# A change to a kernel

A Trainium2 kernel in raw Bass. Each change is traced through the code before it is run; then its result is given, and at the end why.

## The inputs

The reference program's inputs, by name, type and shape:

~~~text
x: float32 [16, 64, 512]
ctx_4096: float32 [16, 64, 512]
pos_BxS2: int32 [16, 64]
mask_BxSxS2_ik0: int32 [16, 64, 64]
mask_1x1xSxS2_ff0: float32 [1, 1, 64, 64]
g_xattn: float32 [2]
g_ffn: float32 [2]
L0_xattn_Wq: float32 [512, 4096]
L0_xattn_Wk: float32 [512, 1024]
L0_xattn_Wv: float32 [512, 1024]
L0_xattn_Wo: float32 [4096, 512]
L0_ffn_gate_w: float32 [16, 512]
L0_ffn_u: float32 [896, 512]
L0_ffn_g: float32 [896, 512]
L0_ffn_d: float32 [512, 896]
L1_xattn_Wq: float32 [4096, 512]
L1_xattn_Wk: float32 [1024, 512]
L1_xattn_Wv: float32 [1024, 512]
L1_xattn_Wo: float32 [512, 4096]
L1_xattn_q_norm_w: float32 [128]
L1_xattn_k_norm_w: float32 [128]
L1_ffn_A: float32 [4, 16, 512]
L1_ffn_B: float32 [4, 512, 16]
L1_ffn_Wr: float32 [4, 512]
~~~

## The kernel

This version passes the check below. Parts that the changes do not touch are left out, as marked.

~~~python
from contextlib import ExitStack
import concourse.bass as bass
import numpy as np
from concourse import mybir
P = 128
B, S, E = 16, 64, 512
T = B * S
NT = T // P
KC = E // P
H, G, D = 32, 8, 128
J = H // G
GB = 4
NB = G // GB
BW = GB * D
HALF = T // 2
PAIRS = NT // 2
JS = J * S
SC = PAIRS * JS
QB = 32
NQ = SC // QB
MAX_POS, THETA = 512, 10000.0
NX, INTER = 16, 56
FI = NX * INTER
FT = FI // P
FH = FI // 2
# ... lines 26 to 28 left out
LM = LX * LR
# ... lines 30 to 32 left out
Q_SCALE = float(1.0 / np.sqrt(D))
# ... lines 34 to 42 left out
def rope_constants():
    inv = np.float32(1.0) / np.float32(THETA) ** (np.arange(0, D, 2, dtype=np.float32) / np.float32(D))
# ... lines 45 to 47 left out
def build(nc, x, ctx_t, pos, mask0, mask1, gate_in, wq0, wq1, wk0, wk1, wv0, wv1, wo0, wo1, up_t, rglu_t, down_t,
# ... lines 49 to 62 left out
    with stack:
# ... lines 64 to 73 left out
        (cos_q, sin_q, ident, ones, gates_in, gates, eps_ln, eps_rms, zero_b, ln_buf, ln_stats_sb, ln_mv,
         ln_sd_sb, ln_rs_sb) = alloc(
            stack, ("cos_q", [P, T], F32), ("sin_q", [P, T], F32), ("ident", [P, P], F32), ("ones", [P, P], F32),
# ... lines 77 to 79 left out
        mask_i, = alloc(stack, ("mask_i", [P, 2, PAIRS, 2, QB], I32))
        mask1_sb, qk_in, qk_w, _ = alloc(stack, ("mask1_sb", [P, 2, QB], F32), ("qk_in", [P, 2], F32), ("qk_w", [P, 1], F32),
# ... lines 82 to 88 left out
        with ExitStack() as a:
            wq_raw, wq_hi, wq_lo = alloc(a, ("wq_raw", [P, KC, J * D], F32), ("wq_hi", [P, KC, J * D], FR), ("wq_lo", [P, KC, J * D], FR))
# ... lines 91 to 94 left out
        with ExitStack() as a:
            _, l_lg, l_top, l_rep, l_ex, l_sum, l_rec, l_m, mT = alloc(
                a, ("pad_lora", [P, KC, J * D], F32), ("l_lg", [P, NT, 8], F32), ("l_top", [P, NT, 8], F32), ("l_rep", [P, NT, 8], F32),
# ... lines 98 to 100 left out
        with ExitStack() as here:
# ... lines 102 to 111 left out
            with ExitStack() as a:
                rope_rows, = alloc(a, ("rope_rows", [P, NT, 2 * D], F32))
# ... lines 114 to 129 left out
        with ExitStack() as here:
# ... lines 131 to 133 left out
            pT, p_hi, p_lo, v_hi, v_lo = alloc(
                here, ("pT", [P, SC], F32), ("p_hi", [P, SC], FR), ("p_lo", [P, SC], FR), ("v_hi", [P, NT, D], FR), ("v_lo", [P, NT, D], FR))
            with ExitStack() as a:
                wo_last_b0, = alloc(a, ("wo_last_b0", [P, 2, E], FR))
            r_t, r_s, r_q, r_pad, s_sb, p_sb = alloc(
                here, ("r_t", [P, SC // 2], F32), ("r_s", [P, NQ], F32),
                ("r_q", [P, NQ], F32), ("r_pad", [P, SC // 2 - 2 * NQ], F32), ("s_sb", [P, SC], F32), ("p_sb", [P, SC], F32))
            kT, qT = alloc(here, ("kT", [P, 2, HALF], F32), ("qT", [P, 2, J, HALF], F32))
            with ExitStack() as a:
                q_t1, q_t2 = alloc(a, ("q_t1", [P, 2, HALF], F32), ("q_t2", [P, 2, HALF], F32))
            q_sq, _ = alloc(here, ("q_sq", [P, J, HALF], F32), ("pad_router", [P, 2 * KC * NX], F32))
# ... lines 145 to 161 left out
        for per_unit, names in ((1, "scored s_turned s_masked mx_part s_max s_shifted p_exp sm_part sm_all p_rec "
                                    "p_normed p_turned p_hi p_lo"),
                                (J, "q_done q_rot o_done o_hi o_lo y_done y_added")):
# ... lines 165 to 193 left out
        def ln_sd(act, c, h, parts=HALVES):
            act.wait_ge(*c("moments", parts[h][1]))
            own = slice(*parts[h])
            nc.scalar.activation(ln_sd_sb[:, own], ln_mv[:, own, 1], ACT.Sqrt, bias=eps_ln[:, 0:1]).then_inc(c["sd"], 1)
        def ln_rs(dve, c, h, parts=HALVES):
            dve.wait_ge(*c("sd", h + 1))
            own = slice(*parts[h])
            nc.vector.reciprocal(ln_rs_sb[:, own], ln_sd_sb[:, own]).then_inc(c["rs"], 1)
        def ln_rs_act(act, c, h, parts=HALVES):
            act.wait_ge(*c("moments", parts[h][1]))
            own = slice(*parts[h])
# ... lines 205 to 241 left out
        def prep_sync(sp):
            c = prep
            for k in range(KC):
                sp.dma_start(kw_raw[0][:, k, :], wv0[0, :, k, :]).then_inc(kv[f"first{k}"], 16)
                sp.dma_start(c_raw[:, k, 0:HALF], ctx_t[0, k]).then_inc(c[f"ctx{k}"], 16)
            for k in range(KC):
                sp.dma_start(c_raw[:, k, HALF:T], ctx_t[1, k]).then_inc(c[f"ctx{KC + k}"], 16)
# ... lines 249 to 253 left out
        def prep_pool(pool):
            c = prep
            nc.gpsimd.memset(ones[:, :], 1.0).then_inc(c["ones"], 1)
# ... lines 257 to 259 left out
            nc.gpsimd.memset(eps_rms[:, :], D * EPS).then_inc(c["consts"], 1)
# ... lines 261 to 269 left out
        def prep_dve(dve):
# ... lines 271 to 276 left out
            nc.vector.tensor_tensor(pos_f[:, :], pos_f[:, :], pos_t[:, :], ALU.add).then_inc(c["pos_ok"], 1)
# ... lines 278 to 281 left out
            for m in range(2 * KC):
# ... lines 283 to 290 left out
                own = slice(half * HALF, (half + 1) * HALF)
                nc.vector.tensor_tensor(cT_lo[:, k, own], c_raw[:, k, own], cT_hi[:, k, own].bitcast(F32), ALU.subtract).then_inc(c["ctx_lo"], 1)
        def prep_act(act):
# ... lines 294 to 297 left out
            for m in range(2 * KC):
# ... lines 299 to 303 left out
                own = slice(half * HALF, (half + 1) * HALF)
                if m == 0:
                    own = slice(2 * P, HALF)
                nc.scalar.activation(cT_hi[:, k, own], c_raw[:, k, own], ACT.Copy).then_inc(c["ctx_hi"], 1)
        def tables_pe(pe, h):
# ... lines 309 to 313 left out
            for kind in range(2):
                for t in range(PAIRS):
                    last = nc.tensor.transpose(ps_b[2 + kind][:, t * P:(t + 1) * P], rope_rows[:, h * PAIRS + t, kind * D:(kind + 1) * D], ident[:, :])
                last.then_inc(c["tables_t"], 1)
        def tables_act(act, h):
            for kind in range(2):
                act.wait_ge(prep["tables_t"], 2 * h + kind + 1)
                nc.scalar.activation((cos_q, sin_q)[kind][:, h * HALF:(h + 1) * HALF], ps_b[2 + kind][:, :], ACT.Copy).then_inc(prep["tables"], 1)
# ... lines 322 to 330 left out
        def kv_sync_spill(sp, n):
            c = kv
            kind, lay, cb = BLOCKS[n]
            own = slice(cb * GB, (cb + 1) * GB)
# ... lines 335 to 338 left out
            elif kind == "k":
                for half in range(2):
                    tok = slice(half * HALF, (half + 1) * HALF)
                    sp.wait_ge(c["k_staged1"], NT * cb + PAIRS * (half + 1))
                    sp.dma_start(kT_dram[1, own, :, tok].rearrange("g p t -> p g t"), kT_st[:, :, tok]).then_inc(c["k_spilled"], 16)
            else:
# ... lines 345 to 347 left out
                for st, dr in ((vs_hi, v_hi_dram), (vs_lo, v_lo_dram)):
                    for g in range(GB):
                        sp.dma_start(dr[lay, cb * GB + g, :, :].rearrange("p (i d) -> p i d", d=D), st[:, :, g * D:(g + 1) * D].bitcast(F32)).then_inc(c["v_spilled"], 16)
        LATE_PARTS = ((0, 4), (4, 6), (6, NT - 1), (NT - 1, NT))
        LATE_SPILLS = 16 * 2 * NT
        def kv_sync_late(sp, part):
# ... lines 354 to 359 left out
            for i in range(i0, i1):
                for st, dr in ((vs_hi, v_hi_dram), (vs_lo, v_lo_dram)):
                    sp.dma_start(dr[lay, cb * GB:(cb + 1) * GB, :, i * D:(i + 1) * D].rearrange("g p d -> p g d"),
                                 st[:, i, :].bitcast(F32).rearrange("p (g d) -> p g d", d=D)).then_inc(c["v_late"], 16)
        def kv_sync(sp):
            for n in range(len(BLOCKS)):
# ... lines 366 to 368 left out
                elif n % 2 == 0:
# ... lines 370 to 380 left out
        def kv_keys_t(pe, cb, i):
# ... lines 382 to 385 left out
            for g in range(GB):
                last = nc.tensor.transpose(ps_b[2 + i % 2][:, g * P:(g + 1) * P], k_t1[:, i % 2, g * D:(g + 1) * D], ident[:, :])
# ... lines 388 to 400 left out
        def kv_late_tile(pe, i):
# ... lines 402 to 405 left out
            elif i < 6:
# ... lines 407 to 410 left out
        def kv_pe(pe):
            c = kv
            pe.wait_ge(prep["ones"], 1)
            for n in range(WARM):
                nc.tensor.matmul(ps_b[2][:, 0:P], ones[:, :], ones[:, :], start=True, stop=True)
            for k in range(KC):
                parts = (("hi", "hi"), ("hi", "lo"), ("lo", "hi"))
                for ctx_part, w_part in parts:
# ... lines 419 to 421 left out
                    elif w_part == "lo":
# ... lines 423 to 434 left out
            for n in range(LATE):
# ... lines 436 to 438 left out
                for i in range(NT) if n else range(4, NT):
# ... lines 440 to 442 left out
                    elif i >= 4:
                        kv_consumed(pe, n, i - 4)
                    elif n == 1:
# ... lines 446 to 449 left out
                    if (kind, lay) == ("k", 0):
                        g, half = divmod(i, 2)
                        own, col = slice(half * HALF, (half + 1) * HALF), slice(g * D, (g + 1) * D)
# ... lines 453 to 487 left out
        def kv_act(act):
# ... lines 489 to 496 left out
            def key_norm(cb, n, i):
# ... lines 498 to 502 left out
                nc.scalar.activation(k_ss[:, 1, :], k_ss[:, 0, :], ACT.Sqrt, bias=eps_ln[:, 0:1], scale=1.0 / D).then_inc(c["k_rms"], 1)
# ... lines 504 to 530 left out
        def kv_pool(pool):
# ... lines 532 to 537 left out
            for n in range(LATE):
                kind, lay, cb = BLOCKS[n]
                if (kind, lay) == ("k", 0):
                    for i in range(NT):
# ... lines 542 to 545 left out
                        nc.gpsimd.tensor_tensor(kT_st[:, g, half * HALF:(half + 1) * HALF], k_t1[:, i % 2, :], k_t2[:, i % 2, :],
                                                ALU.add).then_inc(c["k_staged0"], 1)
# ... lines 548 to 554 left out
        def kv_dve(dve):
            c = kv
            half_d = D // 2
            def rotate_key(cb, n, i):
                half = i % 2
                tok = slice(half * HALF, (half + 1) * HALF)
# ... lines 561 to 566 left out
                nc.vector.tensor_tensor(k_t1[:, i % 2, :], bank[:, :], cos_q[:, tok], ALU.mult).then_inc(c["k_cos"], 1)
                nc.vector.tensor_tensor(k_t2[0:half_d, i % 2, :], bank[half_d:D, :], sin_q[half_d:D, tok], ALU.mult).then_inc(c["k_cos"], 1)
                nc.vector.tensor_tensor(k_t2[half_d:D, i % 2, :], bank[0:half_d, :], sin_q[0:half_d, tok], ALU.mult).then_inc(c["k_read0"], 1)
            def normed_key(cb, n, i):
                dve.wait_ge(c["k_sq"], NT * cb + i + 1)
                nc.vector.tensor_reduce(k_ss[:, 0, :], k_sq[:, :].rearrange("p (g d) -> p g d", g=GB), AX, ALU.add).then_inc(c["k_ssq"], 1)
# ... lines 573 to 579 left out
                nc.vector.tensor_tensor(k_t1[:, i % 2, :].rearrange("p (g d) -> p g d", g=GB), kv_banks[i % 4].rearrange("p (g d) -> p g d", g=GB),
                                        wide(k_ss[:, 2, :], D), ALU.mult).then_inc(c["k_done1"], 1)
            for n in range(LATE):
# ... lines 583 to 585 left out
                for i in range(NT):
                    if kind == "v":
                        kv_values_lo(dve, n, i)
                    elif lay == 0:
# ... lines 590 to 610 left out
        def att_wq_high(act, lay, g, j):
# ... lines 612 to 615 left out
            nc.scalar.activation(wq_hi[:, :, j * D:(j + 1) * D], wq_raw[:, :, j * D:(j + 1) * D], ACT.Copy).then_inc(c["wq_hi"], 1)
        def att_wq_low(pool, lay, g, j):
            c = att[lay]
            pool.wait_ge(*c("wq_hi", 4 * g + j + 1))
            nc.gpsimd.tensor_tensor(wq_lo[:, :, j * D:(j + 1) * D], wq_raw[:, :, j * D:(j + 1) * D],
                                    wq_hi[:, :, j * D:(j + 1) * D].bitcast(F32), ALU.subtract).then_inc(c["wq_lo"], 1)
# ... lines 622 to 636 left out
        def att_mask(eng, lay, u, h):
# ... lines 638 to 648 left out
            eng.tensor_tensor(sc, sc, m, ALU.add).then_inc(c["s_masked"], 1)
        def att_shift(eng, lay, u):
            c = att[lay]
            eng.wait_ge(*c("s_max", u + 1))
            sc = s_sb.rearrange("p (n k) -> p n k", k=QB)
            eng.tensor_tensor(sc, sc, wide(mx_c[:, :], QB), ALU.subtract).then_inc(c["s_shifted"], 1)
        def att_normalise(eng, lay, u):
            c = att[lay]
            eng.wait_ge(*c("p_rec", u + 1))
            pr = p_sb.rearrange("p (n k) -> p n k", k=QB)
            eng.tensor_tensor(pr, pr, wide(p_rec[:, :], QB), ALU.mult).then_inc(c["p_normed"], 1)
# ... lines 660 to 663 left out
        def att_sync(sp, lay):
# ... lines 665 to 667 left out
            def load_k(g, h):
                sp.dma_start(kT[:, h, :], kT_dram[lay, g, :, h * HALF:(h + 1) * HALF]).then_inc(c[f"k_in{h}"], 16)
            def load_v(g):
                sp.dma_start(v_hi[:, :, :].bitcast(F32), v_hi_dram[lay, g].rearrange("p (i d) -> p i d", d=D)).then_inc(c["v_in"], 16)
                sp.dma_start(v_lo[:, :, :].bitcast(F32), v_lo_dram[lay, g].rearrange("p (i d) -> p i d", d=D)).then_inc(c["v_in"], 16)
# ... lines 673 to 699 left out
                att_wq_split(sp, lay, 1)
                att_load_wq(sp, lay, 1)
            sp.wait_ge(*c("scored", 1))
            load_k(1, 0)
            att_wq_split(sp, lay, 2)
            att_load_wq(sp, lay, 2)
            def steady(g, wq, k):
                wo_split(g)
                load_wo(g)
                sp.wait_ge(*c("scored", 2 * g))
                load_k(g, 1)
                if k:
                    sp.wait_ge(*c("scored", 2 * g + 1))
                    load_k(g + 1, 0)
                sp.wait_ge(*c("o_done", 8 * g))
                load_v(g)
                if wq:
                    att_wq_split(sp, lay, g + 2)
                    att_load_wq(sp, lay, g + 2)
            for g in range(1, G - 2):
                steady(g, True, True)
            steady(G - 2, False, True)
            steady(G - 1, False, False)
        LN_BESIDE = {0: (), 1: (0, 1), 2: (2, 3), 3: ()}
        def att_steps(eng, step):
            step(0, 0, True, False, False, False)
            step(0, 1, True, True, False, True)
            step(1, 0, True, True, True, False)
            step(1, 1, True, True, True, True)
            with eng.Fori(2, G - 1) as g:
                step(g, 0, True, True, True, False)
                step(g, 1, True, True, True, True)
            step(G - 1, 0, True, True, True, False)
            step(G - 1, 1, True, True, True, False)
        def wo_parts(lay, g, j):
            if not (isinstance(g, int) and g == G - 1):
                return wo_hi[:, j, :], wo_lo[:, j, :]
            hi = wo_last_a[:, j, :] if j < 2 else (wo_last_b0, wo_last_b1)[lay][:, j - 2, :]
            return hi, wo_last_lo[:, j, :]
        def query_bank(lay, h, j):
            return ps_q[(h + 1 + j) % 2 if lay else j % 2]
        def out_bank(u, t):
            late = isinstance(u, int) and u in (2 * G - 3, 2 * G - 2) and t == PAIRS - 1
# ... lines 743 to 748 stand in the diff
                u = 2 * g + h
                n = 4 * u + j
                if h == 0:
                    pe.wait_ge(*c("wq_hi", 4 * g + j + 1))
                    pe.wait_ge(*c("wq_lo", 4 * g + j + 1))
                if lay == 0:
                    if isinstance(g, int) and n < 2:
# ... lines 756 to 772 stand in the diff
                for k in range(4):
                    last = nc.tensor.matmul(sums_bank(h)[k * QB:(k + 1) * QB, :], ones[:, 0:QB], squares[:, k], start=True, stop=True)
# ... lines 775 to 780 stand in the diff
                elif lay:
                    pe.wait_ge(*lns[2]("lo", NT))
                for t in range(PAIRS):
                    for par in range(2):
                        b = (2 * t + par) * S
                        last = nc.tensor.matmul(ps_s[par * S:(par + 1) * S, t * JS:(t + 1) * JS], kT[:, h, b:b + S], qT[:, h, :, b:b + S],
                                                start=True, stop=True)
                last.then_inc(c["scored"], 1)
            def values(u, h, g):
                pe.wait_ge(*c("p_hi", u + 1))
                pe.wait_ge(*c("p_lo", u + 1))
                pe.wait_ge(*c("v_in", 32 * (g + 1)))
                closing = isinstance(u, int) and u >= 2 * G - 2
                if isinstance(u, int) and u == 0:
                    if lay == 0:
                        pe.wait_ge(kv["v_lo"], 2 * NT * NB)
                    else:
                        pe.wait_ge(lora["a_mean"], 1)
                elif not closing:
                    pe.wait_ge(*c("y_added", 4 * u))
                for half in range(2):
                    if closing:
                        pe.wait_ge(*c("y_added", 4 * u - 2 + half if u < 2 * G - 1 else 4 * u - 3 + 2 * half))
                    for tt in range(2):
                        t = 2 * half + tt
                        cols = slice(t * JS, (t + 1) * JS)
                        for n, (v_part, p_part) in enumerate(((v_hi, p_hi), (v_hi, p_lo), (v_lo, p_hi))):
                            for par in range(2):
                                rows = slice(par * S, (par + 1) * S)
                                last = nc.tensor.matmul(ps_b[2 * half + par][:, tt * JS:(tt + 1) * JS], v_part[rows, h * PAIRS + t, :],
                                                        p_part[rows, cols], start=n == 0, stop=n == 2)
                                if tt == 1 and n == 2:
                                    last.then_inc(c["o_done"], 1)
            def project_out(u, h, g, t):
                if t % 2 == 0:
                    pe.wait_ge(*c("o_hi", 4 * u + t + 2))
                    pe.wait_ge(*c("o_lo", 4 * u + t + 2))
                if t == 0 and h == 0:
                    pe.wait_ge(*c("wo_hi", 4 * g + 4))
                    pe.wait_ge(*c("wo_lo", 4 * g + 4))
                for j in range(J):
                    hi, lo = wo_parts(lay, g, j)
                    last = three(out_bank(u, t)[:, :], o_hi[:, t, j, :], o_lo[:, t, j, :], hi, lo, j == 0, j == J - 1)
                last.then_inc(c["y_done"], 1)
            def step(g, h, do_project, do_score, do_finish, next_wq):
                us, up = 2 * g + h - 1, 2 * g + h - 2
                if before_closing(lay, g, h):
                    return
                if lay == 0 and isinstance(g, int) and (g, h) == (0, 0):
                    kv_late_tile(pe, 0)
                    kv_late_tile(pe, 1)
                    kv_keys_t(pe, NB - 1, NT - 1)
                    project(0, 0, 0)
                    project(0, 0, 1)
                    kv_late_tile(pe, 2)
                    project(0, 0, 2)
                    project(0, 0, 3)
                    kv_late_tile(pe, 3)
                    kv_late_tile(pe, 4)
                    return
                if first_scores(lay, g, h):
                    score(0, 0, 0)
                    project(0, 1, 0)
                    kv_late_tile(pe, 5)
                    project(0, 1, 1)
                    kv_late_tile(pe, 6)
                    kv_late_tile(pe, 7)
                    project(0, 1, 2)
                    project(0, 1, 3)
                    return
                if lay == 0 and isinstance(g, int) and (g, h) == (1, 0):
                    project(1, 0, 0)
                    project(1, 0, 1)
                    score(1, 1, 0)
                    values(0, 0, 0)
                    project(1, 0, 2)
                    project(1, 0, 3)
                    for t in range(PAIRS):
                        project_out(0, 0, 0, t)
                    return
# ... lines 861 to 869 stand in the diff
                if do_project:
                    project(g, h, 0)
                if do_score and lay == 0:
                    score(us, 1 - h, g if h else g - 1)
                    if do_finish and values_ahead(lay, g, h):
                        values(up, h, g - 1)
                if do_project:
                    project(g, h, 1)
                    if at_first:
                        ln_turn(pe, lns[2], PAIRS)
                        ln_turn(pe, lns[2], PAIRS + 1)
                    project(g, h, 2)
                    if at_first:
                        ln_turn(pe, lns[2], PAIRS + 2)
                        ln_turn(pe, lns[2], PAIRS + 3)
                if do_finish and not values_ahead(lay, g, h):
                    values(up, h, g - 1)
                if do_project:
                    project(g, h, 3)
                for t in range(PAIRS):
                    if second_first_scores(lay, g, h) and t == 1:
                        lora_mean_pe(pe, False)
                        square_sums(us + 1, 1)
                    if do_finish:
                        project_out(up, h, g - 1, t)
                    if lay == 0 and last_group(g, h) and t == 2:
                        score(2 * G - 2, 0, G - 1)
            if lay == 0:
                pe.wait_ge(*lns[0]("lo", NT))
            else:
                pe.wait_ge(*lns[2]("lo", PAIRS))
# ... lines 901 to 908 stand in the diff
            values(last - 2, 1, G - 2)
            project(G - 1, 1, 3)
            project_out(last - 2, 1, G - 2, 0)
            if lay:
                square_sums(last, 1)
                score(last, 1, G - 1)
                project_out(last - 2, 1, G - 2, 1)
            else:
                project_out(last - 2, 1, G - 2, 1)
                score(last, 1, G - 1)
            project_out(last - 2, 1, G - 2, 2)
            for n in range(2):
                if n and lay:
                    lora_turn(pe, 0)
                values(last - 1 + n, n, G - 1)
                project_out(last - 2 + n, 1 - n, G - 2 + n, PAIRS - 1)
                for t in range(PAIRS if n else PAIRS - 1):
                    project_out(last - 1 + n, n, G - 1, t)
                    for i in LN_BESIDE[t] if n and lay == 0 else ():
                        ln_turn(pe, lns[1], i)
                    beside(n, t)
        def att_act(act, lay, beside):
            c = att[lay]
            def wo_high(g, j):
                act.wait_ge(*c("wo_in", 16 * (g + 1)))
                if not (isinstance(g, int) and g in (0, G - 1)):
                    act.wait_ge(*c("y_done", 8 * g))
                nc.scalar.activation(wo_parts(lay, g, j)[0], wo_raw[:, j, :], ACT.Copy).then_inc(c["wo_hi"], 1)
            def queries(u, h, j):
                act.wait_ge(*c("q_done", 4 * u + j + 1))
                if j == 0 and not (isinstance(u, int) and u == 0):
                    act.wait_ge(*c("ssq", u))
                bank = query_bank(lay, h, j)
                nc.scalar.activation(q_sq[:, j, :], bank[:, :], ACT.Square).then_inc(c["q_sq"], 1)
                nc.scalar.activation(qT[:, h, j, :], bank[:, :], ACT.Copy, scale=qk_w[:, 0:1]).then_inc(c["q_rot"], 1)
            def norms(u):
                act.wait_ge(*c("ssq_all", u + 1))
                if not (isinstance(u, int) and u == 0):
                    act.wait_ge(*c("s_scaled", u))
                nc.scalar.activation(r_q[:, :], r_s[:, :], ACT.Ln, bias=eps_rms[:, 0:1]).then_inc(c["r_ln"], 1)
                act.wait_ge(*c("r_ln", u + 1))
                nc.scalar.activation(r_q[:, :], r_q[:, :], ACT.Exp, bias=zero_b[:, 0:1], scale=-0.5).then_inc(c["r_q"], 1)
            def last_sums(u):
                act.wait_ge(*c("ssq_t", u + 1))
                sums_of = r_t.rearrange("p (n q) -> p n q", q=QB)
                for k in range(4):
                    for qh in range(2):
                        src = 2 * (k // 2) + qh
                        last = nc.scalar.activation(r_s[k * QB:(k + 1) * QB, qh * NQ // 2:(qh + 1) * NQ // 2],
                                                    sums_of[src * QB:(src + 1) * QB, :, 0], ACT.Copy)
# ... lines 959 to 981 left out
            def step(g, h, do_project, do_score, do_finish, next_wq):
                uq, us, up = 2 * g + h, 2 * g + h - 1, 2 * g + h - 2
# ... lines 984 to 1009 left out
                query_ahead = do_score and do_project and lay and h == 0 and not (isinstance(g, int) and g == 1)
                if query_ahead:
                    queries(uq, 0, 0)
                if do_score and lay:
                    norms(us)
                for j in range(J):
# ... lines 1016 to 1024 left out
                    if do_project and lay:
                        if not (query_ahead and j == 0) and not (isinstance(g, int) and (g, h, j) == (1, 0, 0)):
                            queries(uq, h, j)
# ... lines 1028 to 1051 left out
                if second_first_scores(lay, g, h):
                    lora_mean_act(act)
                    queries(uq + 1, 0, 0)
# ... lines 1055 to 1080 left out
        def att_pool(pool, lay):
# ... lines 1082 to 1086 left out
            def rotate(u, h, j):
# ... lines 1088 to 1090 left out
                nc.gpsimd.tensor_tensor(qT[:, h, j, :], q_t1[:, j % 2, :], q_t2[:, j % 2, :], ALU.add).then_inc(c["q_rot"], 1)
            def step(g, h, do_project, do_score, do_finish, next_wq):
                uq, us = 2 * g + h, 2 * g + h - 1
                def added(j):
                    if do_project and lay == 0:
                        rotate(uq, h, j)
# ... lines 1097 to 1156 left out
                split((), (1,))
                if lay and do_score and not before_closing(lay, g, h):
                    att_shift(pool, lay, us)
                added(3)
                split((), (2,))
                if do_score:
                    att_normalise(pool, lay, us)
                split((), (3,))
                if last_group(g, h):
                    wo_low(G - 1, 0)
                    wo_low(G - 1, 1)
                if do_score and lay == 0 and not before_closing(lay, g, h):
                    att_probs_low(pool, lay, us)
            if lay:
                pool.wait_ge(*c("mask_in", 16))
            att_steps(pool, step)
            if lay:
                lora_pool(pool)
            else:
                for t in range(PAIRS - 1):
                    if t == 2:
                        pool.wait_ge(*c("s_shifted", 2 * G))
                    pool.wait_ge(*c("y_added", 4 * (2 * G - 3) + t + 1))
                    nc.gpsimd.tensor_tensor(x_sb[:, PAIRS + t, :], x_sb[:, PAIRS + t, :], wo_raw[:, t, :], ALU.add).then_inc(c["x_part"], 1)
                pool.wait_ge(*c("p_lo", 2 * G))
        def att_dve(dve, lay, beside):
            c = att[lay]
            def rotate(u, h, j):
                n = 4 * u + j
                dve.wait_ge(*c("q_done", n + 1))
                if not (isinstance(u, int) and n < 2):
                    dve.wait_ge(*c("q_rot", n - 1))
                elif n == 0:
                    dve.wait_ge(kv["k_t"], NT * NB)
                tok = slice(h * HALF, (h + 1) * HALF)
                half = D // 2
                nc.vector.tensor_tensor(q_t1[:, j % 2, :], ps_q[j % 2][:, :], cos_q[:, tok], ALU.mult).then_inc(c["q_cos"], 1)
                nc.vector.tensor_tensor(q_t2[0:half, j % 2, :], ps_q[j % 2][half:D, :], sin_q[half:D, tok], ALU.mult).then_inc(c["q_cos"], 1)
                nc.vector.tensor_tensor(q_t2[half:D, j % 2, :], ps_q[j % 2][0:half, :], sin_q[0:half, tok], ALU.mult).then_inc(c["q_read"], 1)
            def turn_scores(u, h):
                dve.wait_ge(*c("scored", u + 1))
                nc.vector.transpose(s_sb[:, :], ps_s[:, :]).then_inc(c["s_turned"], 1)
                if lay == 0 and not (isinstance(u, int) and u == 2 * G - 1):
# ... lines 1200 to 1206 stand in the diff
                if not (isinstance(u, int) and u == 0):
                    dve.wait_ge(*c("r_ln", u))
                sums_of = r_t.rearrange("p (n q) -> p n q", q=QB)
                for k in range(4):
                    for qh in range(2):
# ... lines 1212 to 1218 stand in the diff
                sc = s_sb.rearrange("p (n a k) -> p n a k", a=2, k=QB)
                factors = r_q.rearrange("p (a n) -> p n a", a=2).unsqueeze(3).to_broadcast([P, NQ // 2, 2, QB])
                nc.vector.tensor_tensor(sc, sc, factors, ALU.mult).then_inc(c["s_scaled"], 1)
            def with_other(dst, src, op):
                for k in range(4):
                    own, other = slice(k * QB, (k + 1) * QB), slice((k ^ 1) * QB, ((k ^ 1) + 1) * QB)
                    last = nc.vector.tensor_tensor(dst[own, :], src[own, :], src[other, :], op)
                return last
            def maxima(u):
                dve.wait_ge(*c("s_masked", u + 1))
                nc.vector.tensor_reduce(mx_a[:, :], s_sb.rearrange("p (n k) -> p n k", k=QB), AX, ALU.max).then_inc(c["mx_part"], 1)
                dve.wait_ge(*c("mx_part", u + 1))
                with_other(mx_c, mx_a, ALU.max).then_inc(c["s_max"], 1)
            def sums(u):
                dve.wait_ge(*c("p_exp", u + 1))
                nc.vector.tensor_reduce(sm_a[:, :], p_sb.rearrange("p (n k) -> p n k", k=QB), AX, ALU.add).then_inc(c["sm_part"], 1)
                dve.wait_ge(*c("sm_part", u + 1))
                with_other(sm_c, sm_a, ALU.add).then_inc(c["sm_all"], 1)
                dve.wait_ge(*c("sm_all", u + 1))
                nc.vector.reciprocal(p_rec[:, :], sm_c[:, :]).then_inc(c["p_rec"], 1)
            def turn_probs(u):
                dve.wait_ge(*c("p_normed", u + 1))
                if lay == 0 and isinstance(u, int) and u == 0:
                    dve.wait_ge(kv["v_late"], LATE_SPILLS)
                nc.vector.transpose(pT[:, :], p_sb[:, :]).then_inc(c["p_turned"], 1)
            def out_low(u, n):
                half, par = divmod(n, 2)
                dve.wait_ge(*c("o_hi", 4 * u + n + 1))
                part = (slice(None), slice(2 * half, 2 * half + 2), slice(None), slice(par * S, (par + 1) * S))
                nc.vector.tensor_tensor(o_lo[part], ps_b[n].rearrange("p (t j q) -> p t j q", t=2, j=J),
                                        o_hi[part].bitcast(F32), ALU.subtract).then_inc(c["o_lo"], 1)
            def add_output(u, h, t):
                n = 4 * u + t
                dve.wait_ge(*c("y_done", n + 1))
                if not (isinstance(u, int) and u == 0):
                    dve.wait_ge(*c("y_added", 4 * u if not (isinstance(u, int) and u == 2 * G - 2) else 4 * u - 4))
                i = h * PAIRS + t
                if lay == 0 and isinstance(u, int) and u == 2 * G - 1 and t < PAIRS - 1:
                    dve.wait_ge(c["x_part"], t + 1)
                nc.vector.scalar_tensor_tensor(x_sb[:, i, :], out_bank(u, t)[:, :], gates[:, lay:lay + 1], x_sb[:, i, :],
                                               ALU.mult, ALU.add).then_inc(c["y_added"], 1)
            def step(g, h, do_project, do_score, do_finish, next_wq):
                uq, us, up = 2 * g + h, 2 * g + h - 1, 2 * g + h - 2
                if before_closing(lay, g, h):
                    return
                def rotated(j):
                    if do_project and lay == 0:
                        rotate(uq, h, j)
# ... lines 1267 to 1295 left out
                    return
                if lay == 0 and isinstance(g, int) and (g, h) == (0, 0):
                    kv_values_lo(dve, LATE, 0)
                    kv_values_lo(dve, LATE, 1)
                    rotated(0)
                    rotated(1)
                    kv_values_lo(dve, LATE, 2)
                    rotated(2)
                    rotated(3)
                    kv_values_lo(dve, LATE, 3)
                    kv_values_lo(dve, LATE, 4)
                    return
                if lay == 0 and isinstance(g, int) and (g, h) == (1, 0):
                    rotated(0)
                    att_probs_low(dve, lay, up)
                    rotated(1)
                    turn_scores(us, 1 - h)
                    out_low(up, 0)
                    out_low(up, 1)
                    maxima(us)
                    rotated(2)
                    out_low(up, 2)
                    out_low(up, 3)
                    sums(us)
                    rotated(3)
                    turn_probs(us)
                    for t in range(PAIRS):
                        end(t)
                    return
                rotated(0)
                if do_score:
                    if lay and not (isinstance(g, int) and (g, h) == (1, 0)):
                        turn_sums(us, 1 - h)
                    turn_scores(us, 1 - h)
                    if lay:
                        scale_scores(us)
                if do_finish:
                    out_low(up, 0)
                    out_low(up, 1)
                rotated(1)
                if do_score:
                    maxima(us)
                rotated(2)
                if do_finish:
# ... lines 1340 to 1349 stand in the diff
                if lay == 0 and last_group(g, h):
                    turn_scores(2 * G - 2, 0)
                if lay == 0 and last_group(g, h):
                    maxima(2 * G - 2)
                else:
                    end(3)
                if do_score and lay:
                    att_probs_low(dve, lay, us)
            if lay:
                dve.wait_ge(*c("qk_in", 16))
                nc.vector.tensor_tensor(qk_w[:, :], qk_in[:, 0:1], qk_in[:, 1:2], ALU.mult).then_inc(c["qk_w"], 1)
                ln_stat(dve, lns[2], NT - 1, lambda i: (moe["x_added"], i + 1))
                ln_rs(dve, lns[2], 1)
                ln_second(dve, lns[2])
            att_steps(dve, step)
            last, ln = 2 * G - 1, lns[2 * lay + 1]
            added = lambda i: c("y_added", 2 * (G - 1) * PAIRS + i + 1)
            if lay:
                turn_sums(last - 1, 0)
                turn_scores(last - 1, 0)
                scale_scores(last - 1)
            else:
                rotate(last, 1, 0)
                add_output(last - 3, 0, 3)
                rotate(last, 1, 1)
                sums(last - 1)
            if lay:
                maxima(last - 1)
            out_low(last - 2, 0)
            out_low(last - 2, 1)
            if lay:
                out_low(last - 2, 2)
                out_low(last - 2, 3)
                sums(last - 1)
                add_output(last - 2, 1, 0)
                turn_sums(last, 1)
                turn_probs(last - 1)
                turn_scores(last, 1)
                scale_scores(last)
                att_probs_low(dve, lay, last - 1)
            else:
                rotate(last, 1, 2)
                rotate(last, 1, 3)
# ... lines 1393 to 1451 left out
        def last_hidden(hT, n0, n1):
            return hT[:, n0 // 4, HALF + n0 % 4 * P:HALF + (n0 % 4 + n1 - n0) * P].rearrange("p (n t) -> p n t", t=P)
# ... lines 1454 to 1457 left out
        def split_parts(m):
# ... lines 1459 to 1462 left out
            own = slice(n * P, (n + 1) * P)
            if w == "g":
                own = slice(NX + n * P if n else 0, NX + (n + 1) * P)
# ... lines 1466 to 1491 left out
        def moe_pe(pe):
            c = moe
            def up(i, r, half, between=None):
# ... lines 1495 to 1498 left out
                for bank, hi, lo, name in ((ps_q[half], gT_hi, gT_lo, "g_done"), (ps_b[half], uT_hi, uT_lo, "u_done")):
# ... lines 1500 to 1503 left out
                    elif name == "g_done" and half == 0:
                        pe.wait_ge(c["x_lg"], i)
                    cols = slice(half * FH, (half + 1) * FH) if name == "u_done" else slice(half * (NX + FH), NX + (half + 1) * FH)
                    for k in range(KC):
                        tok = slice(i * P, (i + 1) * P)
                        last = three(bank[:, 0:cols.stop - cols.start], hT_hi[:, k, tok], hT_lo[:, k, tok], hi[:, k, cols], lo[:, k, cols], k == 0, k == KC - 1)
# ... lines 1510 to 1570 left out
        def moe_act(act):
# ... lines 1572 to 1580 left out
            def silu(i, half):
# ... lines 1582 to 1584 left out
                own = slice(NX, NX + FH) if half == 0 else slice(0, FH)
# ... lines 1586 to 1655 left out
        def moe_dve(dve):
            c = moe
            def route(i, r):
# ... lines 1659 to 1663 left out
                nc.vector.scalar_tensor_tensor(x_mid[:, r:r + 1], x_top[:, r, 0:1], x_top[:, r, 1:2], half_less[:, 0:1], ALU.add, ALU.mult).then_inc(c["x_mid"], 1)
# ... lines 1665 to 1671 left out
                nc.vector.scalar_tensor_tensor(x_w[:, r, :], x_th[:, r, :], 1.0, x_at[:, r, :], ALU.add, ALU.mult).then_inc(c["x_w"], 1)
# ... lines 1673 to 1686 left out
            def add_output(i, r):
                dve.wait_ge(c["down"], i + 1)
                xi = x_sb[:, bass.ds(i, 1), :].rearrange("p o e -> p (o e)")
                nc.vector.scalar_tensor_tensor(xi, ps_b[2 + r][:, :], gates[:, 2:3], xi, ALU.mult, ALU.add).then_inc(c["x_added"], 1)
# ... lines 1691 to 1751 left out
        def lora_mean_pe(pe, first):
# ... lines 1753 to 1755 left out
            for k in range(2) if first else range(2, KC):
                last = nc.tensor.matmul(ps_b[0][:, 0:LN], ones[:, :], a_raw[:, k, :], start=k == 0, stop=k == KC - 1)
# ... lines 1758 to 1762 left out
        def lora_center(pool):
            pool.wait_ge(lora["a_mean"], 1)
            nc.gpsimd.tensor_tensor(a_raw[:, :, :], a_raw[:, :, :], a_mean[:, :].unsqueeze(1).to_broadcast([P, KC, LN]), ALU.add).then_inc(lora["a_c"], 1)
# ... lines 1766 to 1804 left out
        def add_attention(dve, i):
# ... lines 1806 to 1809 left out
            nc.vector.scalar_tensor_tensor(x_sb[:, i, :], ps_b[t][:, :], gates[:, 1:2], x_sb[:, i, :],
                                           ALU.mult, ALU.add).then_inc(att[1]["y_added"], 1)
        def lora_pool(pool):
# ... lines 1813 to 1816 left out
            for t in range(1, PAIRS - 1):
                pool.wait_ge(*att[1]("y_added", 4 * (2 * G - 3) + t + 1))
                nc.gpsimd.tensor_tensor(x_sb[:, PAIRS + t, :], x_sb[:, PAIRS + t, :], wo_raw[:, t, :], ALU.add).then_inc(att[1]["x_part"], 1)
        def lora_pe(pe):
# ... lines 1821 to 1828 left out
            def deltas(h):
                pe.wait_ge(c["m_T"], h + 1)
                for pair in range(2):
# ... lines 1832 to 1834 left out
                    for part in range(2):
                        rows = slice(part * LM, (part + 1) * LM)
                        nc.tensor.matmul(delta_bank(i + part)[:, :], mT[rows, i // 2, :], b_raw[rows, :], start=i + part > 0,
# ... lines 1838 to 1844 left out
        def lora_act(act):
            c = lora
            def exponentials(h):
                act.wait_ge(c["l_sh"], h + 1)
                own = slice(h * PAIRS, (h + 1) * PAIRS)
# ... lines 1850 to 1869 left out
        def lora_dve(dve):
            c = lora
            def route(h):
                own, tiles, done = slice(h * PAIRS, (h + 1) * PAIRS), range(h * PAIRS, (h + 1) * PAIRS), ROUTE_STEPS * h
# ... lines 1874 to 1892 left out
                nc.vector.tensor_reduce(l_sum[:, own], l_ex[:, own, :], AX, ALU.add).then_inc(c["route"], 1)
# ... lines 1894 to 1901 left out
            def add_output(i):
                dve.wait_ge(c["delta"], i + 1)
                nc.vector.tensor_tensor(x_sb[:, i, :], delta_bank(i)[:, :], x_sb[:, i, :], ALU.add).then_inc(c["x_added"], 1)
            def route_last():
                own, tiles, done = slice(PAIRS, NT), range(PAIRS, NT), ROUTE_STEPS
# ... lines 1907 to 1914 left out
                nc.vector.tensor_tensor(l_sum[:, own], l_rep[:, own, 0], l_rep[:, own, 1], ALU.add).then_inc(c["route"], 1)
                nc.vector.tensor_copy(l_top[:, own, 0:2], l_rep[:, own, 0:2]).then_inc(c["route"], 1)
                dve.wait_ge(c["route"], done + 6)
                nc.vector.scalar_tensor_tensor(l_ex[:, own, :], wide(l_sum[:, own], LX), -0.5, l_lg[:, own, 0:LX], ALU.mult, ALU.add).then_inc(c["l_sh"], 1)
# ... lines 1919 to 1926 left out
                nc.vector.scalar_tensor_tensor(l_ex[:, own, :], l_ex[:, own, :], 1.0, l_lg[:, own, 0:LX], ALU.add, ALU.mult).then_inc(c["route"], 1)
# ... lines 1928 to 1974 left out
def groups_in(w):
    return np.ascontiguousarray(w.reshape(KC, P, G, J * D).transpose(2, 1, 0, 3))
# ... lines 1977 to 1984 left out
def laid_out(i):
    mask0 = i["mask_BxSxS2_ik0"].reshape(2, PAIRS, 2, 2, QB, 2, QB).transpose(2, 5, 4, 0, 1, 3, 6).reshape(P, 2, PAIRS, 2, QB)
    mask1 = i["mask_1x1xSxS2_ff0"].reshape(2, QB, 2, QB).transpose(2, 1, 0, 3).reshape(S, 2, QB)
    ctx = i["ctx_4096"].reshape(T, E).T.reshape(KC, P, 2, HALF).transpose(2, 0, 1, 3)
# ... lines 1989 to 2013 left out
~~~

## The check

Each version is built for the chip and then run in the instruction-level simulator with its race detector on. The run must end, and the outputs must be finite and agree with the reference within bounds. A version can fail by a data race, a semaphore race, a deadlock, NaN or inf, wrong values, a read of memory that it has not written, or a refusal by the build. The simulator fills memory that was never written with NaN and refuses most reads of bytes that still belong to an earlier tile.

## Change 1, to the kernel above

~~~diff
--- before.py
+++ after.py
@@ -743,6 +743,10 @@
             return ps_q[u % 2] if late else ps_b[t]
         def sums_bank(h):
             return ps_q[(h + 1) % 2]
+        def folded(u):
+            return not (isinstance(u, int) and u in (0, 1, 2 * G - 1))
+        def fold_part(r):
+            return slice(r * D // 2, (r + 1) * D // 2), slice(r * HALF // 2, (r + 1) * HALF // 2)
         def att_pe(pe, lay, beside):
             c = att[lay]
             def project(g, h, j):
@@ -756,17 +760,26 @@
                         kv_consumed(pe, LATE, n)
                     else:
                         pe.wait_ge(*c("q_read", n - 1))
-                elif j == 1:
-                    if not (isinstance(g, int) and u == 0):
+                else:
+                    if j < 2 and not (isinstance(g, int) and u == 0):
                         pe.wait_ge(*c("ssq_t", u))
-                elif not (isinstance(g, int) and n == 0):
-                    pe.wait_ge(*c("q_rot", n if j == 0 else n - 1))
+                    if j != 1 and not (isinstance(g, int) and n == 0):
+                        pe.wait_ge(*c("q_rot", n if j == 0 else n - 1))
                 bank = query_bank(lay, h, j)
                 for k in range(KC):
                     last = three(bank[:, :], wq_hi[:, k, j * D:(j + 1) * D], wq_lo[:, k, j * D:(j + 1) * D],
                                  hT_hi[:, k, h * HALF:(h + 1) * HALF], hT_lo[:, k, h * HALF:(h + 1) * HALF], k == 0, k == KC - 1)
                 last.then_inc(c["q_done"], 1)
             def square_sums(u, h):
+                if folded(u):
+                    halves = q_sq.rearrange("p j (t c q) -> p c t j q", t=PAIRS, c=4)
+                    for k in range(4):
+                        for r in range(2):
+                            rows, cols = fold_part(r)
+                            last = nc.tensor.matmul(sums_bank(h + r)[k * QB:(k + 1) * QB, cols], ones[rows, 0:QB],
+                                                    halves[rows, k, r * PAIRS // 2:(r + 1) * PAIRS // 2], start=True, stop=True)
+                    last.then_inc(c["ssq"], 1)
+                    return
                 pe.wait_ge(*c("q_sq", 4 * u + 4))
                 pe.wait_ge(*c("q_rot", 4 * u + 3))
                 squares = q_sq.rearrange("p j (t c q) -> p c t j q", t=PAIRS, c=4)
@@ -775,6 +788,8 @@
                 last.then_inc(c["ssq"], 1)
             def score(u, h, g):
                 pe.wait_ge(*c("q_rot", 4 * u + 4))
+                if lay and folded(u):
+                    pe.wait_ge(*c("q_fold", 2 * u + 2))
                 pe.wait_ge(*c(f"k_in{h}", 16 * (g + 1)))
                 if not (isinstance(u, int) and u == 0):
                     pe.wait_ge(*c("s_turned", u))
@@ -861,9 +876,11 @@
                 if second_first_scores(lay, g, h):
                     lora_mean_pe(pe, True)
                 if do_score and lay:
-                    if not (isinstance(g, int) and (g, h) == (1, 0)):
+                    if not folded(us) and not (isinstance(g, int) and (g, h) == (1, 0)):
                         square_sums(us, 1 - h)
                     score(us, 1 - h, g if h else g - 1)
+                    if folded(us):
+                        square_sums(us, 1 - h)
                     if do_finish and values_ahead(lay, g, h):
                         values(up, h, g - 1)
                 at_first = lay and isinstance(g, int) and (g, h) == (0, 0)
@@ -901,8 +918,8 @@
             att_steps(pe, step)
             last = 2 * G - 1
             if lay:
+                score(last - 1, 0, G - 1)
                 square_sums(last - 1, 0)
-                score(last - 1, 0, G - 1)
             project(G - 1, 1, 0)
             project(G - 1, 1, 1)
             project(G - 1, 1, 2)
@@ -1200,7 +1217,12 @@
                     att_mask(dve, lay, u, h)
             def turn_sums(u, h):
                 dve.wait_ge(*c("ssq", u + 1))
-                nc.vector.transpose(r_t[:, :], sums_bank(h)[:, :]).then_inc(c["ssq_t"], 1)
+                if folded(u):
+                    early, late = fold_part(0)[1], fold_part(1)[1]
+                    nc.vector.transpose(r_t[:, early], sums_bank(h)[:, early])
+                    nc.vector.transpose(r_t[:, late], sums_bank(h + 1)[:, late]).then_inc(c["ssq_t"], 1)
+                else:
+                    nc.vector.transpose(r_t[:, :], sums_bank(h)[:, :]).then_inc(c["ssq_t"], 1)
                 if isinstance(u, int) and u == 2 * G - 1:
                     return
                 dve.wait_ge(*c("ssq_t", u + 1))
@@ -1212,7 +1234,15 @@
                         src = 2 * (k // 2) + qh
                         last = nc.vector.tensor_copy(r_s[k * QB:(k + 1) * QB, qh * NQ // 2:(qh + 1) * NQ // 2],
                                                      sums_of[src * QB:(src + 1) * QB, :, 0])
+                        if not folded(u) and (k, qh) == (0, 0):
+                            last.then_inc(c["q_fold"], 2)
                 last.then_inc(c["ssq_all"], 1)
+            def fold_squares(u, r):
+                own, tok = fold_part(r)
+                other = fold_part(1 - r)[0]
+                dve.wait_ge(*c("q_sq", 4 * u + 4))
+                nc.vector.tensor_tensor(q_sq[own, :, tok], q_sq[own, :, tok], q_sq[other, :, tok], ALU.add).then_inc(c["q_fold"], 1)
+                dve.wait_ge(*c("q_fold", 2 * u + 1 + r))
             def scale_scores(u):
                 dve.wait_ge(*c("r_q", u + 1))
                 dve.wait_ge(*c("s_turned", u + 1))
@@ -1340,10 +1370,14 @@
                     out_low(up, 2)
                     out_low(up, 3)
                 rotated(3)
+                if lay and do_project:
+                    fold_squares(uq, 0)
                 end(0)
                 if do_score:
                     sums(us)
                 end(1)
+                if lay and do_project:
+                    fold_squares(uq, 1)
                 end(2)
                 if do_score:
                     turn_probs(us)
~~~

### Trace

1. The hunks in order.
   - New `folded(u)` and `fold_part(r)`. Part 0 is partitions 0:64 with columns 0:256, and part 1 is partitions 64:128 with columns 256:512.
   - `project`: layer 1 now waits on `ssq_t` for j 0 and 1, and on `q_rot` for j 0, 2 and 3.
   - `square_sums`: eight K=64 matmuls into both `ps_q` banks, with no waits of its own.
   - `score`: a wait on `q_fold`.
   - PE step and closing: score comes before the folded sums.
   - `turn_sums`: two transposes, and `q_fold` += 2 for unfolded units.
   - New `fold_squares` on DVE, called twice in the generic step.

2. Arithmetic. `q_sq` is `[P, 4, 512]`. Fold 0 adds partitions 64:128 into 0:64 for tokens 0:256. Fold 1 adds 0:64 into 64:128 for tokens 256:512. The regions are disjoint in token, so fold 1 reads nothing that fold 0 wrote. The view `p c t j q` cut to t in {0,1} covers tokens 0:256, and {2,3} covers 256:512. Each matmul gives 2·4·32 = 256 columns at `cols`. Summing 64 folded rows equals summing 128 rows. `ones` is filled on every partition, so `ones[64:128, 0:32]` is written.

3. Do the two row halves collide in PSUM? r=0 writes `sums_bank(h)` and r=1 writes `sums_bank(h+1)`, which are different banks. The Trainium skill's PSUM page forbids different row tiles in one bank and quadrant at once, and that does not occur. `start=True` in each bank serves one half only, so no bits are lost.

4. Are the banks free when the sums are written? For unit u with h=0, queries j=0..3 use `ps_q[1],[0],[1],[0]`. The sums go to `ps_q[1]` and `ps_q[0]`. The second bank held j=3, which Act releases at `q_rot` 4u+4. The folded branch has no wait, but `score(u)` runs just before it and waits `q_rot` 4u+4 and `q_fold` 2u+2. Both call sites, the step and the closing for unit 14, put score first. This closes both the bank and the `q_sq` read.

5. Next projection. Unit u+1 has h=1, so j=0 uses `ps_q[0]` (late half) and j=1 uses `ps_q[1]` (early half). The new test `j < 2` waits `ssq_t` ≥ u+1, the count reached by unit u's turn. `ssq_t` is raised by the second transpose only, and DVE is strict FIFO, so the first is finished too. Unit 15: j=0 waits `ssq_t` 15, met by `turn_sums(14)`. Unit 0 skips it. The readers use `sums_bank(h + 1)`, matching the writer.

6. Counts of `q_fold`. `turn_sums(0)` gives 2 and `turn_sums(1)` gives 4. Unit 2's folds wait for 5 and 6, and its score waits for 6. A middle unit 7 folds to 15 and 16, and its score wants 16. Unit 14 folds to 29 and 30, wanting 30. Unit 15 returns in `turn_sums` before the copies and adds nothing. Only DVE increments, so no foreign increment can meet a wait. These counts assume `fold_squares` is never reached for units 0 and 1.

7. Is it reached there? The call is guarded by `lay and do_project`, not by `folded`. Step (0,0) of layer 1 has `do_project` true, and so has (0,1). On PE, unit 1's `square_sums` is issued inside step (0,1), and the generic DVE step skips `turn_sums` at (1,0). The printed generic body never turns unit 1, so special handling for (0,1) lies in left-out lines 1267 to 1295, which end in `return`. Whether (0,0) also leaves early is not printed. If it did not, unit 0 would be folded and then summed over all 128 rows, giving wrong norms. The exclusion of 0, 1 and 15 matches steps that bypass the generic body, as `before_closing` shows for 15. This stays open as a risk.

8. Legality of the fold. Its two SBUF inputs start in quadrants 0 and 2. The Trainium skill's VectorE page describes a hang when a later instruction shares the second read quadrant with no wait between. `dve.wait_ge(q_fold)` directly follows each fold. `with_other` already adds operands of this mixed-quadrant kind, with both inputs from one buffer, so the build accepts the form. A start at partition 0 or 64 with 64 partitions is in order.

9. Overwrite of `q_sq`. Act's `queries(u+1, ., 0)` waits `ssq` ≥ u+1, raised after PE has read the folded squares, and PE waited for both folds. Act writes of unit u precede the folds through `q_sq` 4u+4.

10. Could the fold wait deadlock? Fold (u,0) waits for all four Act queries of the step. Those need `project(.,3)`, which follows `values(up)`. Those values need the previous step's `p_hi`, `p_lo` and `y_added`, all ahead of this fold on DVE. `out_low` precedes the fold, so Act and PE are served. Act's exponentials need `maxima`, also earlier. `project_out` needs `o_lo`, also earlier. No printed edge returns to DVE work after the fold.

11. The new `ssq_t` wait at j=0 with `query_ahead`: Act stands on `q_done`, PE waits for `turn_sums(us)`, and DVE must first finish `att_probs_low(us-1)`, which needs Act's `p_hi(us-1)`. It is harmless if Act issues that in the previous step, and the lines of the Act step are left out. The transpose itself waits only on `ssq`, and `r_ln` comes after its increment. Moving `ssq` behind score adds a dependence on `s_turned` us, from the previous DVE step, so no printed cycle appears.

12. Closing. `score(14)` needs `s_turned` 14 from step (7,0) and `q_fold` 30 from the same step. `square_sums(15, 1)` keeps its own waits and writes `ps_q[0]`, as before. The late output banks of units 13 and 14 are untouched.

13. Weighing. The riskiest new access is the wait-free folded write into both `ps_q` banks. It is closed by `score`'s waits before it and the `ssq_t` wait for j 0 and 1 after it. Remaining doubts are the early steps of layer 1 and Act's unseen order. No printed line leads to a failure, so the forecast is a pass, with wrong values next if unit 0 reaches the fold.

Verdict before the run: it passes the check (chance of passing: 70 in 100).

### Result

The version failed with a data race.

~~~text
RaceCondition: Single-core race (core 0)
READ(q_sq) without proper synchronization with prior op WRITE(q_sq) which is DVE instruction #886, but this READ is only synchronized with DVE instructions through #883.
Prior Instruction I-8034 : DVE TensorTensor wait:S[att_q_sq]>=4 out=[dt.float32@q_sq_set:[[2048, 64], [512, 4], [1, 256]]] in=[dt.float32@q_sq_set:[[2048, 64], [512, 4], [1, 256]], dt.float32@q_sq_set+131072:[[2048, 64], [512, 4], [1, 256]]] op=AluOpType.add  update:S[att_q_fold]++1
Current Instruction I-5365 :  PE Matmult wait:S[att_q_rot]>=67 out=[dt.float32@ps_q1_set:[[512, 32], [1, 512]]] in=[dt.float32@q_sq_set:[[2048, 128], [128, 4], [512, 4], [1, 32]], dt.float32@ones_set:[[128, 128], [1, 32]]] start_tensor_calc=True stop_tensor_calc=True tile_size=(128, 32) tile_position=(0, 0) 
~~~

## Trying a fix

Step 7 names this fault. `wait:S[att_q_sq]>=4` is `4 * u + 4` for unit 0, so the DVE add is its fold 0; the PE matmul is its unfolded sum over 128 partitions. Both `fold_squares` calls need `folded(uq)`, which keeps units 0 and 1 out.

~~~diff
--- before.py
+++ after.py
@@ -1371,5 +1371,5 @@
                     out_low(up, 3)
                 rotated(3)
-                if lay and do_project:
+                if lay and do_project and folded(uq):
                     fold_squares(uq, 0)
                 end(0)
@@ -1377,5 +1377,5 @@
                     sums(us)
                 end(1)
-                if lay and do_project:
+                if lay and do_project and folded(uq):
                     fold_squares(uq, 1)
                 end(2)
~~~

Units 0 and 1 keep their plain squares, and only `turn_sums` raises `q_fold` for them, to 2 and 4. Unit 2 then folds to 5 and 6, which its score awaits; later counts follow. Loop units remain folded. The left-out place of `turn_sums(1)` and Act's order could still hide a cycle or another race, but the printed waits cover the banks and `q_sq`, so a pass is likely. Chance of passing: 80 in 100.

The patched version passed the check.

The pass confirms that the race needed the unguarded calls; the patched version was not run on a chip. The patch cures the fault: units 0 and 1 are not folded, and unit 2 starts from `q_fold` 4. Whether unit 1 reached the calls before the patch is not printed. No part of the change is given up, since `folded` already excluded these units from the folded sums. No run tested either guard alone, so neither is proven by itself. No printed line shows another place to mend.

## Why change 1 failed

Where one engine writes bytes that another reads or writes, waits must order the two accesses, directly or through other engines. The rule is in the code's own waits and in the message. Before the change no printed DVE instruction wrote `q_sq`, so waits on Act's counts were enough. A chip would be harmed too: the engines run independently (the Trainium skill, the big picture page), so sums that count half of the rows twice (unit 0), or that miss half of them (a folded unit read before its folds), are possible.

The trace in hindsight. Step 7 quoted the guard, saw the consequence for unit 0, and left it as a risk because an early exit might be unprinted. Its statement that the excluded units match steps that bypass the generic body is false for unit 0.

Printed lines pointed the other way. Layer 0 returns early at (0,0), and in `att_steps` only `step(0, 0, True, False, False, False)` has `do_score` false. The `if do_score:` guards in the generic DVE body therefore have a purpose only if layer 1's (0,0) reaches it.

Step 6's counts rested on that same assumption. With unit 0's two folds and the 4 from `turn_sums`, `q_fold` stands at 6 or more before unit 2 folds. Step 8's closing by `dve.wait_ge` fails with it: waits for 5 and 6 pass at once, so they do not themselves exclude the quadrant hang in the failing version (not run that far). Steps 4 and 9 fail for the same reason: `score`'s wait for `q_fold` 2u+2 is already met before unit 2's folds, so it does not order PE's read after them, and for unit 0 PE never waits for the folds. Step 12's wait for 30 is likewise met before unit 14's folds. In step 4 only the part about the banks holds. In the patched version these counts are as step 6 gives them. Step 8's inference from `with_other` that the build accepts the form held. Step 13's sentence that no printed line leads to a failure is false, as the `if do_score:` guards show. It also ranked wrong values as the alternative, although the unordered read and write make a race the first report.

To carry over. When a new predicate selects a path for some units, compare it with the guard at every producer, consumer and semaphore increment of that path, and run the excluded first unit through each. A guard such as `if do_score:` in a shared body can show which step reaches it.
